# A change to a kernel

A Trainium2 kernel in raw Bass. Each change is traced through the code before it is run; then its result is given, and at the end why.

## The kernel

This version passes the check below. Parts that the changes do not touch are left out, as marked.

~~~python
from contextlib import ExitStack
import concourse.bass as bass
import concourse.mybir as mybir
F32 = mybir.dt.float32
F32R = mybir.dt.float32r
U32 = mybir.dt.uint32
ALU = mybir.AluOpType
ACT = mybir.ActivationFunctionType
AX = mybir.AxisListType
P = 128
EPS = 1e-5
NEG = -1.0e30
# ... lines 13 to 16 left out
        self.sem = ctx.enter_context(nc.semaphore(name))
    def at(self, turn, n=None):
        n = self.per if n is None else n
        return max(turn * (self.per * self.unit) + n * self.unit, 0)
# ... lines 21 to 23 left out
        self.sem = ctx.enter_context(nc.semaphore(name))
# ... lines 25 to 30 left out
def build(nc, t, out):
    x_in = t["L0_attn_x"]
    B, T, C = x_in.shape
    NT = T // P
    KC = C // P
    H, D = t["L0_attn_u"].shape
    HP = H // 2
    E = t["L0_ffn_gate_w"].shape[0]
    F = t["L0_ffn_w1"].shape[2]
# ... lines 40 to 44 left out
    GRP = P // E
    assert (B, T, C, H, D, E, F) == (8, 512, 256, 16, 64, 32, 1024) and GRP == 4
    scratch = lambda name, shape, dt=F32: nc.dram_tensor(name, shape, dt, kind="Internal").ap()
    xnT_hi_d = scratch("xnT_hi_d", (B, P, KC, T))
    xnT_lo_d = scratch("xnT_lo_d", (B, P, KC, T))
    pick_d = scratch("pick_d", (B, E, T))
    x1_d = scratch("x1_d", (B, T, C))
    eo_d = scratch("eo_d", (E, P, C))
    with ExitStack() as whole:
        def sb_in(ctx):
            return lambda name, shape, dt=F32: ctx.enter_context(nc.sbuf_tensor(name, shape, dt))
        def banks(ctx, n, name):
            return [ctx.enter_context(nc.psum_tensor(f"{name}{i}", [P, 512], F32)) for i in range(n)]
        sb = sb_in(whole)
        ident = sb("ident", [P, P])
        merged = sb("merged", [P, KC, E, B])
        half = sb("half", [P, 16])
# ... lines 62 to 80 left out
def attention_constants(g, ctx):
    KC, HP, NT, T, C, H, D = (g[k] for k in ("KC", "HP", "NT", "T", "C", "H", "D"))
    sb = g["sb_in"](ctx)
    W = 3 * P + 2
    return dict(
        W=W,
# ... lines 87 to 94 left out
    KC, C, HC, M1, NB = (g[k] for k in ("KC", "C", "HC", "M1", "NB"))
    sb = g["sb_in"](ctx)
# ... lines 97 to 107 left out
def route_tokens(nc, t, g):
    B, T, C, NT, KC, E, H, D = (g[k] for k in ("B", "T", "C", "NT", "KC", "E", "H", "D"))
    ident, merged, half = g["ident"], g["merged"], g["half"]
    xnT_hi_d, xnT_lo_d, pick_d = g["xnT_hi_d"], g["xnT_lo_d"], g["pick_d"]
# ... lines 112 to 114 left out
    with ExitStack() as ctx:
        sb = g["sb_in"](ctx)
# ... lines 117 to 126 left out
        xT_hi = sb("xT_hi", [P, KC, T], F32R)
        xT_lo = sb("xT_lo", [P, KC, T], F32R)
# ... lines 129 to 133 left out
        den = sb("den", [E, 1])
# ... lines 135 to 150 left out
        ev = lambda name, per, unit=1: Signal(ctx, nc, name, per, unit)
# ... lines 152 to 160 left out
        xT_done, logits_done, exp_done = ev("xT_done", 2), ev("logits_done", 1), ev("exp_done", 1)
# ... lines 162 to 173 left out
        with nc.Block() as block:
# ... lines 175 to 177 left out
                    eng.dma_start(x[u][:, :, :], t["L0_attn_x"][b].rearrange("(n p) c -> p n c", p=P)).then_inc(load[u].sem, load[u].unit)
# ... lines 179 to 214 left out
            def _(eng):
# ... lines 216 to 226 left out
                def gate(b):
                    eng.wait_ge(logits_done.sem, logits_done.at(b - 1))
                    for k in range(KC):
                        eng.wait_ge(xT_done.sem, xT_done.at(b, k + 1))
                        m = eng.matmul(bL[0:E, :], gateT[:, k, :], xT[:, k, :], start=(k == 0), stop=(k == KC - 1))
                    m.then_inc(pe_gate.sem, pe_gate.unit)
# ... lines 233 to 255 left out
                def last(b, i, u):
# ... lines 257 to 260 left out
            def _(eng):
# ... lines 262 to 273 left out
                def exp(b):
                    eng.wait_ge(nmax_done.sem, nmax_done.at(b))
                    eng.wait_ge(pick_done.sem, pick_done.at(b - 1))
                    eng.activation(expd[:, :], logits[:, :], ACT.Exp, bias=nmax[:, 0:1],
                                                 accum_out=den[:, 0:1]).then_inc(exp_done.sem, exp_done.unit)
# ... lines 279 to 297 left out
                def last(b, i, u):
# ... lines 299 to 333 left out
            def _(eng):
# ... lines 335 to 343 left out
                def norm(b, i, u):
                    eng.wait_ge(rstd_done.sem, rstd_done.at(b))
                    eng.wait_ge(pe_merged.sem, pe_merged.at(b - 2))
                    for n in range(NT):
                        eng.tensor_scalar(xn[u][:, n, :], x[u][:, n, :], mv[:, n, 0:1], rstd[:, n:n + 1],
                                                       ALU.subtract, ALU.mult).then_inc(xn_done.sem, xn_done.unit)
# ... lines 350 to 400 left out
                def last(b, i, u):
# ... lines 402 to 431 left out
def attend(nc, t, g):
    B, T, C, NT, KC, H, D, HP, E, F, GRP = (g[k] for k in (
        "B", "T", "C", "NT", "KC", "H", "D", "HP", "E", "F", "GRP"))
    merged, eo_d = g["merged"], g["eo_d"]
    FW = F // GRP
    NF = FW // P
    NTURN = B * HP
    assert E * 2 == NTURN
    ident = g["ident"]
    xnT_hi_d, xnT_lo_d, x1_d = g["xnT_hi_d"], g["xnT_lo_d"], g["x1_d"]
    w_hi, w_lo, w_proj, mask, pos, omega, q_scale, W = (g[k] for k in (
        "w_hi", "w_lo", "w_proj", "mask", "pos", "omega", "q_scale", "W"))
    off = [P * c * (c + 1) // 2 for c in range(NT + 1)]
    offT = [0, 512, 896, 1152, 1280]
    segT = ((0, 512), (512, 896), (896, 1280))
# ... lines 447 to 454 stand in the diff
        rs = sb("rs", [P, NT, 4])
        gl = sb("gl", [P, NT, 2])
        ge = sb("ge", [P, NT, 2])
        gp = sb("gp", [P, NT, 2])
        qkn = sb("qkn", [P, NT, 4 * D])
        slope32 = sb("slope32", [P, NT, 2])
        shift32 = sb("shift32", [P, NT, 2])
        ag = sb("ag", [P, NT, AG], F32R)
        qT = sb("qT", [P, T])
        kT = sb("kT", [P, T])
# ... lines 465 to 497 stand in the diff
        raw_A, squared, r0_done, gate_exp = ev("raw_A", NT - 1), ev("squared", 1), ev("r0_done", 2), ev("gate_exp", 2)
        kT_done, kaug_done, exp_done = ev("kT_done", 1), ev("kaug_done", 1), ev("p_exp", 8)
        pt0_A, pt1_A, y_done, hid_done = ev("pt0_A", 2), ev("pt1_A", 2), ev("y_done", 1), ev("hid_done", 1)
        raw_D, ssd, newton, norm_done = ev("raw_D", 1), ev("ssd", 2), ev("newton", 3), ev("norm_done", 1)
        gate_in, gate_g, qT_done, maxed = ev("gate_in", 2), ev("gate_g", 1), ev("qT_done", 1), ev("maxed", 8)
# ... lines 503 to 509 stand in the diff
        with nc.Block() as block:
# ... lines 511 to 526 stand in the diff
                load_xT(0)
                load_w1(0)
                for name, src in (
# ... lines 530 to 535 left out
                    ("rb", t["L1_ffn_router_b"].partition_broadcast(P)),
                ):
                    eng.dma_start(g[name][:], src).then_inc(g["l1_load"], 16)
# ... lines 539 to 558 stand in the diff
            @block.tensor
# ... lines 560 to 565 stand in the diff
                    elif n == 2:
                        eng.wait_ge(raw_D.sem, raw_D.at(j))
                    else:
                        eng.wait_ge(raw_A.sem, raw_A.at(j, 1))
# ... lines 570 to 607 stand in the diff
                def turn_p(s, h, i):
                    chunks, pe_p = ((0,), (1,), (2, 3))[i], (pe_p0, pe_p1)[h]
                    at = 0
# ... lines 611 to 734 stand in the diff
                def square(j):
                    eng.wait_ge(raw_A.sem, raw_A.at(j))
                    eng.wait_ge(raw_D.sem, raw_D.at(j))
                    eng.wait_ge(ssd.sem, ssd.at(j - 1, 1))
                    eng.activation(sq[:, :, :], raw[:, j % 2, :, 0:2 * P], ACT.Square).then_inc(squared.sem, 1)
                def rsqrt(j):
                    eng.wait_ge(ssd.sem, ssd.at(j))
                    eng.activation(lnv[:, :], ss[:, :], ACT.Ln).then_inc(r0_done.sem, 1)
                    eng.wait_ge(newton.sem, newton.at(j - 1))
                    eng.wait_ge(r0_done.sem, r0_done.at(j, 1))
                    eng.activation(r0[:, :], lnv[:, :], ACT.Exp, scale=-0.5).then_inc(r0_done.sem, 1)
                def gate(j):
                    eng.wait_ge(gate_in.sem, gate_in.at(j))
                    eng.wait_ge(gate_g.sem, gate_g.at(j - 1))
                    eng.activation(ge[:, :, :], ge[:, :, :], ACT.Exp).then_inc(gate_exp.sem, 1)
                    eng.wait_ge(gate_exp.sem, gate_exp.at(j, 1))
                    eng.activation(gp[:, :, :], ge[:, :, :], ACT.Ln, bias=1.0).then_inc(gate_exp.sem, 1)
                def copy_k(j):
                    eng.wait_ge(pe_s.sem, pe_s.at(j - 1))
                    eng.wait_ge(pe_t.sem, pe_t.at(j, 2))
                    eng.activation(kT[:, :], bR[1][:, :], ACT.Copy).then_inc(kT_done.sem, 1)
                def copy_aug(j):
                    eng.wait_ge(pe_t.sem, pe_t.at(j, 3))
                    if j == 0:
# ... lines 759 to 770 stand in the diff
                    pe_p, done = (pe_p0, pe_p1)[h], (pt0_A, pt1_A)[h]
                    if h == 0 and i == 0:
                        eng.wait_ge(pe_y.sem, pe_y.at(s - 1))
                    eng.wait_ge(pe_p.sem, pe_p.at(s, i + 1))
                    x, y = segT[i]
                    eng.activation(probT[h][:, x:y], bR[i][:, 0:y - x], ACT.Copy).then_inc(done.sem, 1)
                def copy_y(s):
                    eng.wait_ge(pe_o.sem, pe_o.at(s // HP - 1))
# ... lines 779 to 829 stand in the diff
                    eng.wait_ge(squared.sem, squared.at(j))
                    eng.tensor_reduce(ss[:, :], sq[:, :, :].rearrange("p n (i d) -> p (n i) d", d=D), AX.X,
                                      ALU.add).then_inc(ssd.sem, 1)
                    eng.wait_ge(ssd.sem, ssd.at(j, 1))
                    eng.tensor_scalar(ss[:, :], ss[:, :], 1.0 / D, EPS, ALU.mult, ALU.add).then_inc(ssd.sem, 1)
                def newton_step(j):
                    eng.wait_ge(r0_done.sem, r0_done.at(j))
                    eng.scalar_tensor_tensor(nw[:, :], r0[:, :], -0.5, r0[:, :], ALU.mult, ALU.mult).then_inc(newton.sem, 1)
                    eng.wait_ge(newton.sem, newton.at(j, 1))
                    eng.tensor_tensor(nw[:, :], nw[:, :], ss[:, :], ALU.mult).then_inc(newton.sem, 1)
                    eng.wait_ge(newton.sem, newton.at(j, 2))
                    eng.scalar_tensor_tensor(rs[:, :, :].rearrange("p n i -> p (n i)"), nw[:, :], 1.5,
                                             r0[:, :], ALU.add, ALU.mult).then_inc(newton.sem, 1)
                def gate_input(j):
# ... lines 844 to 850 left out
                def gate(j):
                    eng.wait_ge(gate_exp.sem, gate_exp.at(j))
                    eng.scalar_tensor_tensor(gl[:, :, :], gl[:, :, :], 0.0, gp[:, :, :], ALU.max, ALU.add).then_inc(gate_g.sem, 1)
                def norm(j):
                    eng.wait_ge(pe_t.sem, pe_t.at(j - 1, 2))
                    eng.tensor_tensor(
                        qkn[:, :, :].rearrange("p n (i d) -> p n i d", d=D),
                        raw[:, j % 2, :, 0:2 * P].rearrange("p n (i d) -> p n i d", d=D),
                        rs[:, :, :].unsqueeze(3).to_broadcast([P, NT, 4, D]), ALU.mult).then_inc(norm_done.sem, 1)
                def copy_q(j):
                    eng.wait_ge(pe_s.sem, pe_s.at(j - 1))
# ... lines 862 to 887 stand in the diff
                        eng.wait_ge(pe_y.sem, pe_y.at(s - 1))
                    eng.wait_ge(pe_p.sem, pe_p.at(s, 2))
                    x, y = segT[1]
                    eng.tensor_copy(probT[h][:, x:y], bR[1][:, 0:y - x]).then_inc(done.sem, 1)
                def copy_hidden(m):
# ... lines 893 to 902 stand in the diff
                        eng.wait_ge(pe_o.sem, pe_o.at(b, n + 1))
                        eng.tensor_tensor(xr[:, n, :], bQ[n % 2][:, 0:C], xr[:, n, :], ALU.add).then_inc(o_done.sem, 1)
                take_raw(0)
# ... lines 906 to 957 stand in the diff
                    half = qaug32[h:h + D, :]
                    eng.wait_ge(consts.sem, consts.at(0, 3 + 2 * i))
                    eng.affine_select(out=half, in_=half, compare_op=ALU.is_ge, fill=1.0, base=1, pattern=[[0, T]],
                                      channel_multiplier=-1).then_inc(consts.sem, 1)
                    eng.wait_ge(consts.sem, consts.at(0, 4 + 2 * i))
                    eng.affine_select(out=half, in_=half, compare_op=ALU.is_ge, fill=0.0, base=3, pattern=[[0, T]],
                                      channel_multiplier=-1).then_inc(consts.sem, 1)
                eng.wait_ge(consts.sem, consts.at(0, 7))
                eng.memset(slope32[:, :, :], 0.0).then_inc(consts.sem, 1)
                def augment(j):
# ... lines 968 to 976 left out
                    eng.tensor_copy(ag[:, :, 0:AG:D], slope32[:, :, :]).then_inc(aug_done.sem, 1)
                    eng.wait_ge(aug_done.sem, aug_done.at(j, 3))
                    eng.tensor_tensor(ag[:, :, 1:AG:D], slope32[:, :, :], ag[:, :, 0:AG:D].bitcast(F32),
                                      ALU.subtract).then_inc(aug_done.sem, 1)
                    eng.tensor_copy(ag[:, :, 2:AG:D], shift32[:, :, :]).then_inc(aug_done.sem, 1)
                    eng.wait_ge(aug_done.sem, aug_done.at(j, 5))
                    eng.tensor_tensor(ag[:, :, 3:AG:D], shift32[:, :, :], ag[:, :, 2:AG:D].bitcast(F32),
                                      ALU.subtract).then_inc(aug_done.sem, 1)
# ... lines 985 to 1010 stand in the diff
    ident, half, pick_d, x1_d, eo_d = g["ident"], g["half"], g["pick_d"], g["x1_d"], g["eo_d"]
    w1n, w2n, wk, m1n, m2n, rn, rb, backT, b1 = (g[k] for k in (
        "w1n", "w2n", "wk", "m1n", "m2n", "rn", "rb", "backT", "b1"))
    with ExitStack() as ctx:
        sb = g["sb_in"](ctx)
# ... lines 1016 to 1024 left out
        with ExitStack() as c2:
# ... lines 1026 to 1041 left out
            def filled(n):
                dst, width, srcs = jobs[n]
                rows, cols = dst[0].shape[0], width * len(srcs or (0,) * KC)
# ... lines 1045 to 1047 left out
            with nc.Block() as block:
# ... lines 1049 to 1061 left out
                def _(eng):
                    for n, (dst, width, srcs) in enumerate(jobs):
# ... lines 1064 to 1071 left out
                        else:
                            for i, src in enumerate(srcs):
                                rows, cols = src.shape
# ... lines 1075 to 1095 left out
        xr = sb("xr3", [P, NT, C])
        x1 = sb("x1", [P, 2, NT, C])
        xT_hi = sb("xT3_hi", [P, 2, KC, T], F32R)
        xT_lo = sb("xT3_lo", [P, 2, KC, T], F32R)
        shutT = sb("shutT", [NB, 2, T], F32R)
        pick4 = sb("pick4", [P, T])
        eo = sb("eo3", [P, C])
# ... lines 1103 to 1121 left out
        ev = lambda name, per, unit=1: Signal(ctx, nc, name, per, unit)
# ... lines 1123 to 1132 left out
        with nc.Block() as block:
# ... lines 1134 to 1162 left out
            def _(eng):
                def add(b):
# ... lines 1165 to 1233 left out
                def first():
# ... lines 1235 to 1249 left out
                def last(b):
# ... lines 1251 to 1255 left out
            def _(eng):
# ... lines 1257 to 1278 left out
                def last(b):
# ... lines 1280 to 1291 left out
            def _(eng):
                def norm(b):
# ... lines 1294 to 1396 left out
~~~

## The check

Each version is built for the chip and then run in the instruction-level simulator with its race detector on. The run must end, and the outputs must be finite and agree with the reference within bounds. A version can fail by a data race, a semaphore race, a deadlock, NaN or inf, wrong values, a read of memory that it has not written, or a refusal by the build. The simulator fills memory that was never written with NaN and refuses most reads of bytes that still belong to an earlier tile.

## Change 1, to the kernel above

~~~diff
--- before.py
+++ after.py
@@ -447,8 +447,8 @@
     AG = D + 4
     with ExitStack() as ctx:
         sb = g["sb_in"](ctx)
-        xT_hi = sb("cT_hi", [P, KC, T], F32R)
-        xT_lo = sb("cT_lo", [P, KC, T], F32R)
+        xT_hi = sb("cT_hi", [P, 2, KC, T], F32R)
+        xT_lo = sb("cT_lo", [P, 2, KC, T], F32R)
         raw = sb("raw", [P, 2, NT, W])
         sq = sb("sq", [P, NT, 2 * P])
         ss = sb("ssq", [P, NT * 4])
@@ -465,33 +465,37 @@
         kaug = sb("kaug", [P, T], F32R)
         qaug32 = sb("qaug32", [P, T])
         qaug = sb("qaug", [P, T], F32R)
-        v = sb("v", [P, NT, P])
-        prob = [sb(f"prob{h}", [P, off[NT]]) for h in range(2)]
+        v = sb("v", [P, 3, NT, P])
+        prob = [[sb(f"prob{u}{h}", [P, off[NT]]) for h in range(2)] for u in range(2)]
         probT = [sb(f"probT{h}", [P, off[NT]]) for h in range(2)]
         low = sb("low", [P, 2 * NT])
         den = sb("dens", [P, 2 * NT])
         rec = sb("rec", [P, 2 * NT])
         yT = sb("yT", [P, HP, T])
         xr = sb("xr", [P, NT, C])
-        v_ring = sb("v_ring", [P, 2, NT, P])
         lnv = sb("lnv", [P, NT * 4])
         r0 = sb("r0", [P, NT * 4])
         nw = sb("nw", [P, NT * 4])
         w1 = sb("w1", [P, KC, F])
-        w1b = sb("w1b", [1, F])
+        bias1 = sb("bias1", [P, FW])
         w2 = sb("w2", [P, GRP * NF, C])
-        w2b = sb("w2b", [1, C])
+        bias2 = sb("bias2", [P, C])
         tok = sb("tok", [P, KC, E])
-        one = sb("one", [1, E])
         hid = sb("hid", [P, FW])
         hidT = sb("hidT", [P, NF, P])
         eo = sb("eo", [P, C])
         bank = g["banks"](ctx, 8, "at")
         bQ, bR, bS = bank[0:2], bank[2:5], bank[5:8]
         bY = bR[2]
+        bX = bS[0]
+        order = [(c, h) for c in reversed(range(NT)) for h in range(2)]
+        place = {(3, 0): (0, 0), (3, 1): (1, 0), (2, 0): (2, 0), (2, 1): (0, 0),
+                 (1, 0): (1, 0), (1, 1): (2, 0), (0, 0): (1, 2 * P), (0, 1): (2, 2 * P)}
         ev = lambda name, per, unit=1: Signal(ctx, nc, name, per, unit)
-        xT_load, xr_load, xr_store = ev("xT_load", 2, 16), ev("xr_load", 1, 16), ev("xr_store", 1, 16)
-        w1_load, w2_load, eo_store = ev("w1_load", 2, 16), ev("w2_load", 2, 16), ev("eo_store", 1, 16)
+        xr_load, xr_store = ev("xr_load", 1, 16), ev("xr_store", 1, 16)
+        xT_load = [ev(f"xT_load{u}", 2, 16) for u in range(2)]
+        w1_load, w2_load, eo_store = ev("w1_load", 1, 16), ev("w2_load", 1, 16), ev("eo_store", 1, 16)
+        bias1_load, bias2_load, biased = ev("bias1_load", GRP, 16), ev("bias2_load", 1, 16), ev("biased", 1)
         pe_q, pe_t, pe_s, pe_y, pe_o = ev("pe_q", NT), ev("pe_t", 3), ev("pe_s", 8), ev("pe_y", 1), ev("pe_o", 4)
         pe_p0, pe_p1 = ev("pe_p0", 3), ev("pe_p1", 3)
         pe_h, pe_hT, pe_eo = ev("pe_h", 1), ev("pe_hT", 1), ev("pe_eo", 1)
@@ -503,7 +507,7 @@
         rec_done, p_done, pt0_D, pt1_D = ev("rec_done", 2), ev("p_done", 2), ev("pt0_D", 1), ev("pt1_D", 1)
         o_done, hidT_done, eo_done = ev("o_done", 4), ev("hidT_done", 1), ev("eo_done", 1)
         qaug_done = ev("qaug_done", 1)
-        aug_done, v_taken, v_done = ev("aug_done", 6), ev("v_taken", 1), ev("v_done", 1)
+        aug_done, v_done = ev("aug_done", 6), ev("v_done", 1)
         consts, tok_done = ev("consts", 8), ev("tok_done", 1)
         def first_of(s):
             return s % 2 == 1, (s - 1) // 2
@@ -511,16 +515,23 @@
             @block.sync
             def _(eng):
                 def load_xT(b):
-                    eng.dma_start(xT_hi[:, :, :].bitcast(F32), xnT_hi_d[b]).then_inc(xT_load.sem, 16)
-                    eng.dma_start(xT_lo[:, :, :].bitcast(F32), xnT_lo_d[b]).then_inc(xT_load.sem, 16)
+                    eng.wait_ge(pe_q.sem, pe_q.at((b - 1) * HP - 1))
+                    eng.dma_start(xT_hi[:, b % 2, :, :].bitcast(F32), xnT_hi_d[b]).then_inc(xT_load[b % 2].sem, 16)
+                    eng.dma_start(xT_lo[:, b % 2, :, :].bitcast(F32), xnT_lo_d[b]).then_inc(xT_load[b % 2].sem, 16)
                 def load_w1(m):
                     eng.wait_ge(pe_h.sem, pe_h.at(m - 1))
                     eng.dma_start(w1[:, :, :], t["L0_ffn_w1"][m, 0:C, :].rearrange("(k p) f -> p k f", p=P)).then_inc(w1_load.sem, 16)
-                    eng.dma_start(w1b[:, :], t["L0_ffn_w1"][m, C:C + 1, :]).then_inc(w1_load.sem, 16)
+                    eng.wait_ge(biased.sem, biased.at(m - 1))
+                    for j in range(GRP):
+                        eng.dma_start(bias1[j * E:(j + 1) * E, :], t["L0_ffn_w1"][m, C, j * FW:(j + 1) * FW].partition_broadcast(E)).then_inc(
+                            bias1_load.sem, 16)
                 def load_w2(m):
                     eng.wait_ge(pe_eo.sem, pe_eo.at(m - 1))
                     eng.dma_start(w2[:, :, :], t["L0_ffn_w2"][m, 0:F, :].rearrange("(j p) c -> p j c", p=P)).then_inc(w2_load.sem, 16)
-                    eng.dma_start(w2b[:, :], t["L0_ffn_w2"][m, F:F + 1, :]).then_inc(w2_load.sem, 16)
+                    eng.wait_ge(eo_done.sem, eo_done.at(m - 1))
+                    if m == 0:
+                        eng.wait_ge(consts.sem, consts.at(0, 2))
+                    eng.dma_start(bias2[0:E, :], t["L0_ffn_w2"][m, F, :].partition_broadcast(E)).then_inc(bias2_load.sem, 16)
                 def store_eo(m):
                     eng.wait_ge(eo_done.sem, eo_done.at(m))
                     eng.dma_start(eo_d[m], eo[:, :]).then_inc(eo_store.sem, 16)
@@ -539,20 +550,24 @@
                 eng.dma_start(g["backT"][g["M1"]:g["M1"] + 1, :], t["L1_ffn_b2"].unsqueeze(0)).then_inc(g["l1_load"], 16)
                 with nc.allow_non_contiguous_dma(reason="1024 biases, once"):
                     eng.dma_start(g["b1"][:, :], t["L1_ffn_b1"].rearrange("(h p) -> p h", p=P)).then_inc(g["l1_load"], 16)
-                for b in range(B):
-                    eng.wait_ge(xr_store.sem, xr_store.at(b - 1))
-                    eng.dma_start(xr[:, :, :], t["L0_attn_x"][b].rearrange("(n p) c -> p n c", p=P)).then_inc(xr_load.sem, 16)
-                    for i in range(HP // 2):
-                        m = b * (HP // 2) + i
+                load_xT(1)
+                for s in range(1, NTURN + 1):
+                    first, m = first_of(s)
+                    b = s // HP
+                    if first:
                         load_w2(m)
-                        if i == HP // 2 - 2 and b < B - 1:
-                            eng.wait_ge(pe_q.sem, pe_q.at(b * HP + HP - 1))
-                            load_xT(b + 1)
                         if m + 1 < E:
                             load_w1(m + 1)
+                        if s % HP == 1:
+                            eng.wait_ge(xr_store.sem, xr_store.at(b - 1))
+                            eng.dma_start(xr[:, :, :], t["L0_attn_x"][b].rearrange("(n p) c -> p n c", p=P)).then_inc(xr_load.sem, 16)
+                    else:
+                        if s % HP == HP - 2 and b + 2 < B:
+                            load_xT(b + 2)
                         store_eo(m)
-                    eng.wait_ge(o_done.sem, o_done.at(b))
-                    eng.dma_start(x1_d[b].rearrange("(n p) c -> p n c", p=P), xr[:, :, :]).then_inc(xr_store.sem, 16)
+                        if s % HP == 0:
+                            eng.wait_ge(o_done.sem, o_done.at(b - 1))
+                            eng.dma_start(x1_d[b - 1].rearrange("(n p) c -> p n c", p=P), xr[:, :, :]).then_inc(xr_store.sem, 16)
                 eng.wait_ge(xr_store.sem, xr_store.at(B - 1))
                 eng.wait_ge(eo_store.sem, eo_store.at(E - 1))
                 eng.wait_ge(g["l1_load"], 9 * 16)
@@ -560,6 +575,7 @@
             def _(eng):
                 def project(j, n):
                     if n == 0:
+                        eng.wait_ge(xT_load[(j // HP) % 2].sem, xT_load[(j // HP) % 2].at(j // HP // 2))
                         eng.wait_ge(raw_A.sem, raw_A.at(j - 1, 2))
                     elif n == 1:
                         eng.wait_ge(raw_A.sem, raw_A.at(j - 1, 3))
@@ -570,38 +586,50 @@
                     start = True
                     for k in range(KC):
                         for a, w in ((xT_lo, w_hi), (xT_hi, w_lo), (xT_hi, w_hi)):
-                            m = eng.matmul(bQ[n % 2][:, 0:W], a[:, k, n * P:(n + 1) * P], w[:, k, j % HP, :],
+                            m = eng.matmul(bQ[n % 2][:, 0:W], a[:, (j // HP) % 2, k, n * P:(n + 1) * P], w[:, k, j % HP, :],
                                            start=start, stop=(k == KC - 1 and a is xT_hi and w is w_hi))
                             start = False
                     m.then_inc(pe_q.sem, 1)
-                def scores(s, c):
+                def scores(c):
                     for h in range(2):
-                        i = 2 * c + h
-                        if i == 0:
-                            eng.wait_ge(maxed.sem, maxed.at(s - 1))
-                        elif i >= 3:
-                            eng.wait_ge(maxed.sem, maxed.at(s, i - 2))
+                        i, at = place[c, h]
                         rows = slice(h * D, (h + 1) * D)
-                        eng.matmul(bS[i % 3][:, 0:(c + 1) * P], qT[rows, c * P:(c + 1) * P], kT[rows, 0:(c + 1) * P],
+                        eng.matmul(bS[i][:, at:at + (c + 1) * P], qT[rows, c * P:(c + 1) * P], kT[rows, 0:(c + 1) * P],
                                    start=True, stop=False)
                     for h in range(2):
-                        i = 2 * c + h
+                        i, at = place[c, h]
                         rows = slice(h * D, (h + 1) * D)
-                        m = eng.matmul(bS[i % 3][:, 0:(c + 1) * P], qaug[rows, c * P:(c + 1) * P],
+                        m = eng.matmul(bS[i][:, at:at + (c + 1) * P], qaug[rows, c * P:(c + 1) * P],
                                        kaug[rows, 0:(c + 1) * P], start=False, stop=True)
                         m.then_inc(pe_s.sem, 1)
-                def turn_qk(j):
+                def scores_3(s):
+                    eng.wait_ge(maxed.sem, maxed.at(s - 1))
+                    if s > 1:
+                        first, m = first_of(s - 1)
+                        if first:
+                            eng.wait_ge(biased.sem, biased.at(m))
+                        else:
+                            eng.wait_ge(eo_done.sem, eo_done.at(m))
+                    scores(3)
+                def scores_2(s):
+                    eng.wait_ge(maxed.sem, maxed.at(s, 1))
+                    scores(2)
+                def scores_10(s):
+                    eng.wait_ge(maxed.sem, maxed.at(s, 3))
+                    scores(1)
+                    scores(0)
+                def turn_q(j):
                     eng.wait_ge(norm_done.sem, norm_done.at(j))
-                    eng.wait_ge(pt0_A.sem, pt0_A.at(j - 1, 1))
                     for n in range(NT):
                         m = eng.transpose(bR[0][:, n * P:(n + 1) * P], qkn[:, n, 0:P], ident[:, :])
                     m.then_inc(pe_t.sem, 1)
-                    eng.wait_ge(pt0_D.sem, pt0_D.at(j - 1))
+                def turn_k(j):
                     for n in range(NT):
                         m = eng.transpose(bR[1][:, n * P:(n + 1) * P], qkn[:, n, P:2 * P], ident[:, :])
                     m.then_inc(pe_t.sem, 1)
+                def turn_aug(j):
                     eng.wait_ge(aug_done.sem, aug_done.at(j))
-                    eng.wait_ge(pt0_A.sem, pt0_A.at(j - 1, 2))
+                    eng.wait_ge(y_done.sem, y_done.at(j - 2))
                     for n in range(NT):
                         m = eng.transpose(bR[2][0:AG, n * P:(n + 1) * P], ag[:, n, :].bitcast(F32), ident[:, :])
                     m.then_inc(pe_t.sem, 1)
@@ -611,124 +639,121 @@
                     for kc in chunks:
                         for c in range(kc, NT):
                             m = eng.transpose(bR[i][:, at:at + P],
-                                              prob[h][:, off[c] + kc * P:off[c] + (kc + 1) * P], ident[:, :])
+                                              prob[s % 2][h][:, off[c] + kc * P:off[c] + (kc + 1) * P], ident[:, :])
                             at += P
                     m.then_inc(pe_p.sem, 1)
                 def turn_p0(s):
                     eng.wait_ge(p_done.sem, p_done.at(s, 1))
-                    turn_p(s, 0, 0)
-                    turn_p(s, 0, 1)
-                    eng.wait_ge(y_done.sem, y_done.at(s - 1))
-                    turn_p(s, 0, 2)
+                    for i in range(3):
+                        turn_p(s, 0, i)
                 def turn_p1(s):
                     eng.wait_ge(p_done.sem, p_done.at(s, 2))
-                    if s + 1 == NTURN:
-                        eng.wait_ge(pt0_A.sem, pt0_A.at(s))
-                        eng.wait_ge(pt0_D.sem, pt0_D.at(s))
-                    eng.wait_ge(qT_done.sem, qT_done.at(min(s + 1, NTURN - 1)))
+                    eng.wait_ge(pt0_A.sem, pt0_A.at(s, 1))
                     turn_p(s, 1, 0)
-                    eng.wait_ge(kT_done.sem, kT_done.at(min(s + 1, NTURN - 1)))
+                    eng.wait_ge(pt0_D.sem, pt0_D.at(s))
                     turn_p(s, 1, 1)
-                    eng.wait_ge(kaug_done.sem, kaug_done.at(min(s + 1, NTURN - 1)))
+                    eng.wait_ge(pt0_A.sem, pt0_A.at(s, 2))
                     turn_p(s, 1, 2)
                 def values(s):
+                    eng.wait_ge(v_done.sem, v_done.at(s))
+                    eng.wait_ge(pt1_D.sem, pt1_D.at(s))
                     eng.wait_ge(pt1_A.sem, pt1_A.at(s))
-                    eng.wait_ge(pt1_D.sem, pt1_D.at(s))
-                    eng.wait_ge(v_done.sem, v_done.at(s))
                     for kc in range(NT):
                         for h in range(2):
-                            m = eng.matmul(bY[h * D:(h + 1) * D, kc * P:T], v[:, kc, h * D:(h + 1) * D],
+                            m = eng.matmul(bY[h * D:(h + 1) * D, kc * P:T], v[:, s % 3, kc, h * D:(h + 1) * D],
                                            probT[h][:, offT[kc]:offT[kc + 1]], start=(kc == 0), stop=(kc == NT - 1))
                     m.then_inc(pe_y.sem, 1)
                 def hidden(m, s):
-                    eng.wait_ge(raw_A.sem, raw_A.at(min(s + 2, NTURN - 1), 2))
+                    eng.wait_ge(maxed.sem, maxed.at(s, 4))
                     eng.wait_ge(tok_done.sem, tok_done.at(m))
                     eng.wait_ge(w1_load.sem, w1_load.at(m))
-                    for k in range(KC + 1):
+                    for k in range(KC):
                         for j in range(GRP):
-                            o = bQ[0][j * E:(j + 1) * E, 0:FW]
-                            if k < KC:
-                                p = eng.matmul(o, tok[:, k, :], w1[:, k, j * FW:(j + 1) * FW], start=(k == 0), stop=False)
-                            else:
-                                p = eng.matmul(o, one[:, :], w1b[:, j * FW:(j + 1) * FW], start=False, stop=True,
-                                               tile_position=(0, j * E))
+                            p = eng.matmul(bX[j * E:(j + 1) * E, 0:FW], tok[:, k, :], w1[:, k, j * FW:(j + 1) * FW],
+                                           start=(k == 0), stop=(k == KC - 1))
                     p.then_inc(pe_h.sem, 1)
                 def turn_hidden(m, s):
-                    eng.wait_ge(raw_A.sem, raw_A.at(min(s + 2, NTURN - 1), 3))
+                    if s < NTURN:
+                        eng.wait_ge(maxed.sem, maxed.at(s, 4))
                     eng.wait_ge(hid_done.sem, hid_done.at(m))
                     for f in range(NF):
-                        p = eng.transpose(bQ[1][:, f * P:(f + 1) * P], hid[:, f * P:(f + 1) * P], ident[:, :])
+                        p = eng.transpose(bX[:, f * P:(f + 1) * P], hid[:, f * P:(f + 1) * P], ident[:, :])
                     p.then_inc(pe_hT.sem, 1)
                 def expert_output(m):
                     eng.wait_ge(hidT_done.sem, hidT_done.at(m))
                     eng.wait_ge(w2_load.sem, w2_load.at(m))
                     for f in range(NF):
                         for j in range(GRP):
-                            eng.matmul(bQ[0][j * E:(j + 1) * E, 0:C], hidT[:, f, j * E:(j + 1) * E],
-                                       w2[:, j * NF + f, :], start=(f == 0), stop=(f == NF - 1 and j > 0))
-                    p = eng.matmul(bQ[0][0:E, 0:C], one[:, :], w2b[:, :], start=False, stop=True, tile_position=(0, 0))
+                            p = eng.matmul(bX[j * E:(j + 1) * E, 0:C], hidT[:, f, j * E:(j + 1) * E],
+                                           w2[:, j * NF + f, :], start=(f == 0), stop=(f == NF - 1))
                     p.then_inc(pe_eo.sem, 1)
-                def output(b, m, j):
-                    eng.wait_ge(raw_A.sem, raw_A.at(min(j, NTURN - 1)))
-                    eng.wait_ge(eo_done.sem, eo_done.at(m))
+                def output(b):
+                    last = min(b * HP + HP + 2, NTURN - 1)
                     eng.wait_ge(y_done.sem, y_done.at(b * HP + HP - 1))
                     for n in range(NT):
-                        if n >= 2:
+                        if n < 2:
+                            eng.wait_ge(raw_A.sem, raw_A.at(last, n + 2))
+                        else:
                             eng.wait_ge(o_done.sem, o_done.at(b, n - 1))
                         for h in range(HP):
                             m = eng.matmul(bQ[n % 2][:, 0:C], yT[:, h, n * P:(n + 1) * P], w_proj[:, h, :],
                                            start=(h == 0), stop=(h == HP - 1))
                         m.then_inc(pe_o.sem, 1)
-                eng.wait_ge(xT_load.sem, xT_load.at(0))
                 for j in range(2):
                     for n in range(NT):
                         project(j, n)
-                turn_qk(0)
+                turn_q(0)
+                turn_k(0)
+                turn_aug(0)
                 eng.wait_ge(consts.sem, consts.at(0))
                 eng.wait_ge(qaug_done.sem, qaug_done.at(0))
-                for s in range(NTURN):
+                for s in range(NTURN + 1):
                     first, m = first_of(s)
-                    eng.wait_ge(qT_done.sem, qT_done.at(s))
-                    eng.wait_ge(kT_done.sem, kT_done.at(s))
-                    eng.wait_ge(kaug_done.sem, kaug_done.at(s))
-                    for c in range(NT):
-                        scores(s, c)
-                        if s + 2 < NTURN:
-                            if c == 0:
-                                if (s + 2) % HP == 0:
-                                    eng.wait_ge(xT_load.sem, xT_load.at((s + 2) // HP))
-                                if s > 0:
-                                    eng.wait_ge(o_done.sem, o_done.at((s - 1) // HP - 1))
-                                    if first:
-                                        eng.wait_ge(eo_done.sem, eo_done.at(m - 1))
-                                    else:
-                                        eng.wait_ge(hid_done.sem, hid_done.at(m))
-                            project(s + 2, c)
+                    if s < NTURN:
+                        eng.wait_ge(qT_done.sem, qT_done.at(s))
+                        eng.wait_ge(kT_done.sem, kT_done.at(s))
+                        eng.wait_ge(kaug_done.sem, kaug_done.at(s))
+                        scores_3(s)
+                    else:
+                        eng.wait_ge(y_done.sem, y_done.at(s - 2))
                     if s > 0:
-                        values(s - 1)
+                        turn_p0(s - 1)
+                    if s + 2 < NTURN:
+                        eng.wait_ge(o_done.sem, o_done.at((s - 1) // HP - 1))
+                        project(s + 2, 0)
+                    if s < NTURN:
+                        scores_2(s)
+                    if s > 0:
+                        turn_p1(s - 1)
+                    if s + 2 < NTURN:
+                        project(s + 2, 1)
+                    if s < NTURN:
+                        scores_10(s)
+                    if s > 0:
                         if first:
                             hidden(m, s)
                         else:
                             turn_hidden(m, s)
-                    turn_p0(s)
+                        values(s - 1)
+                    if s + 2 < NTURN:
+                        project(s + 2, 2)
                     if s + 1 < NTURN:
-                        turn_qk(s + 1)
+                        turn_q(s + 1)
+                        turn_k(s + 1)
+                        turn_aug(s + 1)
                     if s > 0 and not first:
                         expert_output(m)
-                    turn_p1(s)
+                    if s + 2 < NTURN:
+                        project(s + 2, 3)
                     if s > 0 and s % HP == 0:
-                        output(s // HP - 1, m, s + 2)
-                values(NTURN - 1)
-                turn_hidden(E - 1, NTURN)
-                expert_output(E - 1)
-                output(B - 1, E - 1, NTURN)
+                        output(s // HP - 1)
             @block.scalar
             def _(eng):
                 eng.preload_act_table_set("natural_log_exp_and_others")
                 def take_raw(j, n):
                     eng.wait_ge(pe_q.sem, pe_q.at(j, n + 1))
                     if n == 1:
-                        eng.wait_ge(v_taken.sem, v_taken.at(j - 2))
+                        eng.wait_ge(v_done.sem, v_done.at(j - 2))
                         eng.wait_ge(norm_done.sem, norm_done.at(j - 2))
                         eng.wait_ge(gate_in.sem, gate_in.at(j - 2))
                     eng.activation(raw[:, j % 2, n, :], bQ[n % 2][:, 0:W], ACT.Copy).then_inc(raw_A.sem, 1)
@@ -759,12 +784,12 @@
                         eng.wait_ge(consts.sem, consts.at(0))
                     eng.activation(kaug[0:AG, :], bR[2][0:AG, :], ACT.Copy).then_inc(kaug_done.sem, 1)
                 def exps(s, c):
-                    if c == 0:
+                    if c == NT - 1:
                         eng.wait_ge(rec_done.sem, rec_done.at(s - 1))
                     for h in range(2):
-                        i = 2 * c + h
+                        i = order.index((c, h))
                         eng.wait_ge(maxed.sem, maxed.at(s, i + 1))
-                        sl = prob[h][:, off[c]:off[c + 1]]
+                        sl = prob[s % 2][h][:, off[c]:off[c + 1]]
                         eng.activation(sl, sl, ACT.Exp, scale=-1.0, bias=low[:, i:i + 1],
                                        accum_out=den[:, i:i + 1]).then_inc(exp_done.sem, 1)
                 def copy_p(s, h, i):
@@ -779,51 +804,58 @@
                     eng.wait_ge(pe_y.sem, pe_y.at(s))
                     eng.activation(yT[:, s % HP, :], bY[:, :], ACT.Copy).then_inc(y_done.sem, 1)
                 def gelu(m):
-                    eng.wait_ge(pe_h.sem, pe_h.at(m))
-                    eng.wait_ge(pe_hT.sem, pe_hT.at(m - 1))
-                    eng.activation(hid[:, :], bQ[0][:, 0:FW], ACT.Gelu).then_inc(hid_done.sem, 1)
+                    eng.wait_ge(biased.sem, biased.at(m))
+                    eng.activation(hid[:, :], hid[:, :], ACT.Gelu).then_inc(hid_done.sem, 1)
                     eng.preload_act_table_set("natural_log_exp_and_others")
-                for n in range(1, NT):
-                    take_raw(0, n)
-                square(0)
-                rsqrt(0)
-                gate(0)
-                for n in range(1, NT):
-                    take_raw(1, n)
-                square(1)
+                for j in range(2):
+                    for n in range(1, NT):
+                        take_raw(j, n)
+                    if j == 0:
+                        square(0)
+                        rsqrt(0)
+                        gate(0)
                 copy_k(0)
                 copy_aug(0)
-                rsqrt(1)
-                gate(1)
-                for s in range(NTURN):
+                for s in range(NTURN + 1):
                     first, m = first_of(s)
-                    for c in range(NT):
-                        exps(s, c)
-                        if s + 2 < NTURN and c < NT - 1:
-                            take_raw(s + 2, c + 1)
+                    if s + 1 < NTURN:
+                        square(s + 1)
+                    if s > 0 and not first:
+                        gelu(m)
+                    if s > 0:
+                        copy_p(s - 1, 0, 0)
+                        copy_p(s - 1, 0, 2)
+                    if s < NTURN:
+                        exps(s, 3)
+                    if s + 1 < NTURN:
+                        rsqrt(s + 1)
+                    if s < NTURN:
+                        exps(s, 2)
+                    if s > 0:
+                        copy_p(s - 1, 1, 0)
+                        copy_p(s - 1, 1, 2)
+                    if s + 1 < NTURN:
+                        gate(s + 1)
                     if s + 2 < NTURN:
-                        square(s + 2)
+                        take_raw(s + 2, 1)
+                    if s < NTURN:
+                        exps(s, 1)
                     if s > 0:
                         copy_y(s - 1)
-                    copy_p(s, 0, 0)
-                    copy_p(s, 0, 2)
+                    if s < NTURN:
+                        exps(s, 0)
                     if s + 2 < NTURN:
-                        rsqrt(s + 2)
+                        take_raw(s + 2, 2)
                     if s + 1 < NTURN:
                         copy_k(s + 1)
                         copy_aug(s + 1)
-                    if first:
-                        gelu(m)
-                    copy_p(s, 1, 0)
-                    copy_p(s, 1, 2)
                     if s + 2 < NTURN:
-                        gate(s + 2)
-                copy_y(NTURN - 1)
+                        take_raw(s + 2, 3)
             @block.vector
             def _(eng):
                 def take_raw(j):
                     eng.wait_ge(pe_q.sem, pe_q.at(j, 1))
-                    eng.wait_ge(v_taken.sem, v_taken.at(j - 2))
+                    eng.wait_ge(v_done.sem, v_done.at(j - 2))
                     eng.wait_ge(squared.sem, squared.at(j - 2))
                     eng.tensor_copy(raw[:, j % 2, 0, :], bQ[0][:, 0:W]).then_inc(raw_D.sem, 1)
                 def mean_square(j):
@@ -862,26 +894,28 @@
                     eng.wait_ge(pe_t.sem, pe_t.at(j, 1))
                     eng.tensor_scalar(qT[:, :], bR[0][:, :], q_scale[:, 0:1], None, ALU.mult).then_inc(qT_done.sem, 1)
                 def lows(s, c):
-                    if c == 0:
-                        eng.wait_ge(pe_p1.sem, pe_p1.at(s - 1))
+                    if c == NT - 1:
+                        eng.wait_ge(pe_p1.sem, pe_p1.at(s - 2))
                         eng.wait_ge(exp_done.sem, exp_done.at(s - 1))
                     for h in range(2):
-                        i = 2 * c + h
-                        eng.wait_ge(pe_s.sem, pe_s.at(s, i + 1))
+                        i, at = place[c, h]
+                        k = order.index((c, h))
+                        eng.wait_ge(pe_s.sem, pe_s.at(s, 8 if c < 2 else k + 1))
                         eng.tensor_tensor_reduce(
-                            out=prob[h][:, off[c]:off[c + 1]], in0=bS[i % 3][:, 0:(c + 1) * P],
+                            out=prob[s % 2][h][:, off[c]:off[c + 1]], in0=bS[i][:, at:at + (c + 1) * P],
                             in1=mask[:, (NT - 1 - c) * P:T], scale=-1.0, scalar=-LOWEST, op0=ALU.add, op1=ALU.min,
-                            accum_out=low[:, i:i + 1]).then_inc(maxed.sem, 1)
-                def divide(s, c0, c1, n):
-                    eng.wait_ge(exp_done.sem, exp_done.at(s, 2 * c1))
-                    eng.reciprocal(rec[:, 2 * c0:2 * c1], den[:, 2 * c0:2 * c1]).then_inc(rec_done.sem, 1)
-                    eng.wait_ge(rec_done.sem, rec_done.at(s, n))
-                    for c in range(c0, c1):
-                        for h in range(2):
-                            sl = prob[h][:, off[c]:off[c + 1]]
-                            p = eng.tensor_scalar(sl, sl, rec[:, 2 * c + h:2 * c + h + 1], None, ALU.mult)
-                            if c == NT - 1:
-                                p.then_inc(p_done.sem, 1)
+                            accum_out=low[:, k:k + 1]).then_inc(maxed.sem, 1)
+                def divide(s, half):
+                    eng.wait_ge(exp_done.sem, exp_done.at(s, 4 * half + 4))
+                    eng.reciprocal(rec[:, 4 * half:4 * half + 4], den[:, 4 * half:4 * half + 4]).then_inc(rec_done.sem, 1)
+                    eng.wait_ge(rec_done.sem, rec_done.at(s, half + 1))
+                    for h in range(2):
+                        for c in ((3, 2), (1, 0))[half]:
+                            k = order.index((c, h))
+                            sl = prob[s % 2][h][:, off[c]:off[c + 1]]
+                            p = eng.tensor_scalar(sl, sl, rec[:, k:k + 1], None, ALU.mult)
+                        if half == 1:
+                            p.then_inc(p_done.sem, 1)
                 def copy_p(s, h):
                     pe_p, done = (pe_p0, pe_p1)[h], (pt0_D, pt1_D)[h]
                     if h == 0:
@@ -893,10 +927,20 @@
                     eng.wait_ge(pe_hT.sem, pe_hT.at(m))
                     eng.wait_ge(pe_eo.sem, pe_eo.at(m - 1))
                     eng.tensor_copy(hidT[:, :, :], bQ[1][:, 0:FW].rearrange("p (f q) -> p f q", f=NF)).then_inc(hidT_done.sem, 1)
+                def add_bias(m):
+                    eng.wait_ge(bias1_load.sem, bias1_load.at(m))
+                    eng.wait_ge(pe_h.sem, pe_h.at(m))
+                    eng.wait_ge(pe_hT.sem, pe_hT.at(m - 1))
+                    eng.tensor_tensor(hid[:, :], bX[:, 0:FW], bias1[:, :], ALU.add).then_inc(biased.sem, 1)
+                def copy_hidden(m):
+                    eng.wait_ge(pe_hT.sem, pe_hT.at(m))
+                    eng.wait_ge(pe_eo.sem, pe_eo.at(m - 1))
+                    eng.tensor_copy(hidT[:, :, :], bX[:, 0:FW].rearrange("p (f q) -> p f q", f=NF)).then_inc(hidT_done.sem, 1)
                 def copy_expert_output(m):
                     eng.wait_ge(pe_eo.sem, pe_eo.at(m))
                     eng.wait_ge(eo_store.sem, eo_store.at(m - 1))
-                    eng.tensor_copy(eo[:, :], bQ[0][:, 0:C]).then_inc(eo_done.sem, 1)
+                    eng.wait_ge(bias2_load.sem, bias2_load.at(m))
+                    eng.tensor_tensor(eo[:, :], bX[:, 0:C], bias2[:, :], ALU.add).then_inc(eo_done.sem, 1)
                 def output(b):
                     eng.wait_ge(xr_load.sem, xr_load.at(b))
                     for n in range(NT):
@@ -906,52 +950,55 @@
                 mean_square(0)
                 newton_step(0)
                 gate_input(0)
+                norm(0)
                 gate(0)
-                norm(0)
                 take_raw(1)
                 eng.wait_ge(consts.sem, consts.at(0))
                 eng.tensor_copy(qaug[:, :], qaug32[:, :]).then_inc(qaug_done.sem, 1)
                 copy_q(0)
-                mean_square(1)
-                newton_step(1)
-                gate_input(1)
-                for s in range(NTURN):
+                for s in range(NTURN + 1):
                     first, m = first_of(s)
-                    lows(s, 0)
+                    if s < NTURN:
+                        lows(s, 3)
+                    if s > 0:
+                        copy_p(s - 1, 0)
                     if s + 2 < NTURN:
                         take_raw(s + 2)
-                    lows(s, 1)
                     if s + 1 < NTURN:
+                        mean_square(s + 1)
+                    if s < NTURN:
+                        lows(s, 2)
+                    if s > 0:
+                        copy_p(s - 1, 1)
+                    if s + 1 < NTURN:
+                        newton_step(s + 1)
+                        gate_input(s + 1)
+                        norm(s + 1)
                         gate(s + 1)
-                        norm(s + 1)
-                    lows(s, 2)
-                    lows(s, 3)
-                    divide(s, 0, 3, 1)
-                    divide(s, 3, 4, 2)
-                    if s + 2 < NTURN:
-                        mean_square(s + 2)
-                    if s > 0 and not first:
-                        copy_hidden(m)
-                    copy_p(s, 0)
+                    if s < NTURN:
+                        lows(s, 1)
+                        lows(s, 0)
+                    if s > 0:
+                        if first:
+                            add_bias(m)
+                        else:
+                            copy_hidden(m)
+                    if s < NTURN:
+                        divide(s, 0)
                     if s + 1 < NTURN:
                         copy_q(s + 1)
-                    if s + 2 < NTURN:
-                        newton_step(s + 2)
-                        gate_input(s + 2)
+                    if s < NTURN:
+                        divide(s, 1)
                     if s > 0 and not first:
                         copy_expert_output(m)
-                    copy_p(s, 1)
                     if s > 0 and s % HP == 0:
                         output(s // HP - 1)
-                copy_hidden(E - 1)
-                copy_expert_output(E - 1)
-                output(B - 1)
             @block.gpsimd
             def _(eng):
                 eng.iota(qaug32[:, :], pattern=[[-1, T]], base=T // 2, channel_multiplier=0,
                          allow_small_or_imprecise_dtypes=True).then_inc(consts.sem, 1)
                 eng.memset(tok[:, :, :], 0.0)
-                eng.memset(one[:, :], 1.0).then_inc(consts.sem, 1)
+                eng.memset(bias2[:, :], 0.0).then_inc(consts.sem, 1)
                 eng.memset(ag[:, :, :].bitcast(F32), 0.0)
                 eng.memset(kaug[:, :].bitcast(F32), 0.0).then_inc(consts.sem, 1)
                 for i, h in enumerate(range(0, P, D)):
@@ -985,26 +1032,21 @@
                 def take_v(j):
                     eng.wait_ge(raw_A.sem, raw_A.at(j))
                     eng.wait_ge(raw_D.sem, raw_D.at(j))
-                    eng.wait_ge(v_done.sem, v_done.at(j - 2))
-                    eng.tensor_copy(v_ring[:, j % 2, :, :], raw[:, j % 2, :, 2 * P:3 * P]).then_inc(v_taken.sem, 1)
+                    eng.wait_ge(pe_y.sem, pe_y.at(j - 3))
+                    eng.tensor_copy(v[:, j % 3, :, :], raw[:, j % 2, :, 2 * P:3 * P]).then_inc(v_done.sem, 1)
                 def take_tokens(m):
                     eng.wait_ge(pe_h.sem, pe_h.at(m - 1))
                     eng.tensor_copy(tok[:, :, 0:B], merged[:, :, m, :]).then_inc(tok_done.sem, 1)
                 eng.wait_ge(consts.sem, consts.at(0))
                 augment(0)
-                for j in range(2):
-                    take_v(j)
+                take_v(0)
                 for s in range(NTURN):
                     first, m = first_of(s)
                     if first:
                         take_tokens(m)
                     if s + 1 < NTURN:
+                        take_v(s + 1)
                         augment(s + 1)
-                    eng.wait_ge(v_taken.sem, v_taken.at(s))
-                    eng.wait_ge(pe_y.sem, pe_y.at(s - 1))
-                    eng.tensor_copy(v[:, :, :], v_ring[:, s % 2, :, :]).then_inc(v_done.sem, 1)
-                    if s + 2 < NTURN:
-                        take_v(s + 2)
 def second_layer(nc, t, out, g):
     B, T, C, NT, KC, E, NB, HC, M1, TOPK, GRP, F = (g[k] for k in (
         "B", "T", "C", "NT", "KC", "E", "NB", "HC", "M1", "TOPK", "GRP", "F"))
~~~

### Trace

1. Hunks, in order.
- Allocation: `xT_hi`/`xT_lo` get two slots, `v` three, `prob` two sets. `v_ring`, `w1b`, `w2b`, `one` go; `bias1`, `bias2` come. `bX = bS[0]`, `order` and `place` remap banks. `xT_load` is split in two, `w1_load`/`w2_load` become per 1, `v_taken` goes.
- Sync: load functions, and a loop over s = 1..64.
- Tensor: `project` takes an xT slot; the scores are split in three; `turn_qk` is split; expert work moves from `bQ` to `bX`; the loop runs over 65 trips.
- Scalar and vector: `v_done` replaces `v_taken`, `exps`/`lows`/`divide` use new indices, `add_bias` is added, `norm` moves before `gate`, the loops are skewed.
- Gpsimd: `bias2` memset, `take_v` straight into a three-slot `v`.

2. Space, bytes per partition. Growth: xT 8192, prob 10240, v against v_ring 0, bias1 +1024, w1b −4096, bias2 against w2b 0, one −128: net +15232. Printed tensors: attend about 127.9 K bytes; `w_hi`/`w_lo` 2·(2·8·386·4) = 49408; `w_proj` 8192; mask 2048; ident, merged and half 2624. That is about 190200 of the about 208 KiB that the Trainium skill's SBUF page leaves after descriptor scratch. The layer-one constants (`w1n`, `w2n`, `wk`, ...) have their shapes in left-out lines, so no total can be formed. Open, with roughly 22 KB to spare for them.

3. Score banks. `place` puts (3,0) in bank 0, (3,1) in 1, (2,0) in 2, (2,1) in 0, (1,0) and (0,0) in 1, (1,1) and (0,1) in 2, the last of each pair at column 256. Widths 256 and 128 fit in 512. Does `start=True` for (0,0) spoil (1,0)? The PSUM page says it clears bits, not data, and (1,0) has already had its `stop=True`. Does a read of (1,0) collide with writes of (0,0)? `lows` waits `pe_s.at(s, 8 if c < 2 else k + 1)`, so all writes are done. `scores_2` reuses bank 0 after `maxed.at(s, 1)`; bank 2 is free since `maxed.at(s - 1)`. `scores_10` reuses banks 1 and 2 after maxed 3, when (3,1) and (2,0) have been read. Row tiles 0 and 64 never share an open bank: bank 1 takes h=0 and bank 2 h=1 in the last two chunks.

4. Expert work in bank 0. `hidden` waits `maxed.at(s, 4)`, which covers (2,1), the last reader. The next write is `scores_3(s + 1)`, which waits `biased.at(m)` after an odd s and `eo_done.at(m)` after an even one. Trip 1: s−1 = 0 had no expert work, and `if s > 1` skips it. Trip 64: `turn_hidden(31)` waits `hid_done.at(31)`, which follows `biased.at(31)`. Within an even trip, `expert_output` waits `hidT_done`. No overlap remains.

5. Biases. `bias1[j*E:(j+1)*E]` gets columns j·256 of row C, the value that the ones-matmul added in each group. `bias2` rows 0..31 get the bias, the others 0, matching the old add at `tile_position=(0, 0)`. Who writes rows 32..127 before `eo`? The memset raises `consts` to 2, sync waits `consts.at(0, 2)` before the DMA, and vector waits `bias2_load`. The wait is carried through. Reloads wait `biased.at(m - 1)` and `eo_done.at(m - 1)`. `bias1_load` has four DMAs, and only the full 64 per expert is waited for, as the DMA page requires. Both adds have one PSUM input and one SBUF input: legal on VectorE.

6. The old `copy_hidden`, reading `bQ[1]`, remains in the source. Does it run? The second `def copy_hidden(m)` rebinds the name before the calls, so `bX` is read.

7. xT. `load_xT(b)` waits `pe_q.at((b - 1) * HP - 1)`. For b=2 that is turn 7, the last reader of slot 0, projected in trip 5; the load is issued at s=6. `project(16, 0)` in trip 14 waits `xT_load[0]` at 64. All waits for 32 precede `pe_q` of turn 7, so no count can be met by the wrong load. For b=1 nothing is waited on but the earlier block; its closing lines are left out.

8. v and raw. `take_v(j)` writes slot j%3 after `pe_y.at(j - 3)`, so the old reader is done. `raw` slot j%2 is rewritten after `v_done.at(j - 2)` by both engines; scalar also waits `norm_done` and `gate_in`, while vector waits `squared`.

9. Banks bR. `turn_p0(s-1)` overwrites bR[0..2] after `qT_done`, `kT_done`, `kaug_done` of s. `turn_p1` waits pt0_A 1, pt0_D and pt0_A 2 in turn. `values` waits pt1_D and pt1_A before writing `bY`. `turn_q`/`turn_k` for s+1 carry no bank wait of their own; is one missing? `values(s - 1)`, earlier on the same queue, has waited both pt1 signals. `turn_aug(s+1)` waits `y_done.at(s - 1)`. At s=64, `y_done.at(62)` guards bR[2], and `values(62)` guarded the rest.

10. Softmax buffers. `lows(s, 3)` writes `prob[s % 2]` after `pe_p1.at(s - 2)`, and `low` after `exp_done.at(s - 1)`. `low`, `den` and `rec` all use `order.index`. `divide(s, 0)` waits exp 4, covering chunks 3 and 2; `divide(s, 1)` waits 8. `p_done` fires only in the second half, once per h. `den` is guarded by `rec_done.at(s - 1)`.

11. `norm` before `gate`. `norm` reads `rs` and prints no wait on `newton`. Formerly `gate`'s wait on `gate_exp` stood between. The Vector page says a same-engine read-after-write is not safe without a semaphore or an intervening op. `gate_input` now stands between; it has two increments per turn (`ev("gate_in", 2)`), but lines 844 to 850 are left out. At least one other vector op does intervene if both increments come from instructions there. The ordering cannot be proved from print; the suspicion stays small.

12. Deadlock, middle trip s=10 (m=4, even).
- Tensor: scores_3(10) needs maxed(9) and biased(4), both from trip 9; then turn_p0(9) needs p_done(9).
- Scalar: square(11), gelu(4), copies of p(9), exps(10,3), rsqrt(11), which needs vector's mean_square(11). That needs squared(11), already issued, and vector's take_raw(12), fed by project(12,0).
- Vector: lows(10,2) needs scores_2, which needs maxed 1. newton_step needs rsqrt, placed before scalar's exps(10,2). gate(11) needs scalar gate, after copies of p1, which need turn_p1, which needs copies already issued.
- Tensor: project(12,2) needs vector's take; turn_q needs norm; turn_aug needs copy_y(9), which precedes copy_aug on scalar. project(12,3) follows expert_output(4), which needs vector's copy_hidden, issued before divide and copy_q.
No cycle.

13. Ends. Prologue: project(1,2) needs vector's take_raw(1), after gate(0), which needs scalar's gate(0), placed before its take_raw(1,·); project(1,0) needs only turn 0 copies. It runs. Trip 8: `output(0)` waits raw_A of turn 10 at 2 and 3, taken by scalar in trip 8 from projections issued before it. project(11,0) in trip 9 waits `o_done.at(0)`. Trip 64: `last` is 63, y_done(63) comes from scalar's copy_y in that trip, and sync's store waits `o_done.at(7)`. `xr` for b loads at s=8b+1 after `xr_store.at(b - 1)`, issued at s=8b.

14. Weighing. No printed line shows a fault. Among the places that rest on left-out lines are total space (step 2) and the `rs` order (step 11). The riskiest new access is the expert matmul into score bank 0, closed by `eng.wait_ge(maxed.sem, maxed.at(s, 4))` and the `biased`/`eo_done` waits in `scores_3`. The forecast is a pass, with a refusal for space as the chief alternative.

Verdict before the run: it passes the check (chance of passing: 77 in 100).

### Result

The version passed the check. It also gave the right result on a Trainium2 chip.

## Why change 1 passed

A near version failed with a semaphore race:

~~~text
SemaphoreRace: SP (I-995) increments semaphore 137:xT_load from 32 to 48 and is not ordered after PE (I-1463)'s wait for it >= 32, which can be met by SP (I-976) (incremented it to 16), SP (I-977) (incremented it to 32) and also by SP (I-977) (incremented it to 32) and this update: on hardware the wait may pass after either.
~~~

From that version to this one:

~~~diff
--- before.py
+++ after.py
@@ -493,5 +493,6 @@
                  (1, 0): (1, 0), (1, 1): (2, 0), (0, 0): (1, 2 * P), (0, 1): (2, 2 * P)}
         ev = lambda name, per, unit=1: Signal(ctx, nc, name, per, unit)
-        xT_load, xr_load, xr_store = ev("xT_load", 2, 16), ev("xr_load", 1, 16), ev("xr_store", 1, 16)
+        xr_load, xr_store = ev("xr_load", 1, 16), ev("xr_store", 1, 16)
+        xT_load = [ev(f"xT_load{u}", 2, 16) for u in range(2)]
         w1_load, w2_load, eo_store = ev("w1_load", 1, 16), ev("w2_load", 1, 16), ev("eo_store", 1, 16)
         bias1_load, bias2_load, biased = ev("bias1_load", GRP, 16), ev("bias2_load", 1, 16), ev("biased", 1)
@@ -516,6 +517,6 @@
                 def load_xT(b):
                     eng.wait_ge(pe_q.sem, pe_q.at((b - 1) * HP - 1))
-                    eng.dma_start(xT_hi[:, b % 2, :, :].bitcast(F32), xnT_hi_d[b]).then_inc(xT_load.sem, 16)
-                    eng.dma_start(xT_lo[:, b % 2, :, :].bitcast(F32), xnT_lo_d[b]).then_inc(xT_load.sem, 16)
+                    eng.dma_start(xT_hi[:, b % 2, :, :].bitcast(F32), xnT_hi_d[b]).then_inc(xT_load[b % 2].sem, 16)
+                    eng.dma_start(xT_lo[:, b % 2, :, :].bitcast(F32), xnT_lo_d[b]).then_inc(xT_load[b % 2].sem, 16)
                 def load_w1(m):
                     eng.wait_ge(pe_h.sem, pe_h.at(m - 1))
@@ -575,5 +576,5 @@
                 def project(j, n):
                     if n == 0:
-                        eng.wait_ge(xT_load.sem, xT_load.at(j // HP))
+                        eng.wait_ge(xT_load[(j // HP) % 2].sem, xT_load[(j // HP) % 2].at(j // HP // 2))
                         eng.wait_ge(raw_A.sem, raw_A.at(j - 1, 2))
                     elif n == 1:
~~~

The easiest break is the new prefetch. `load_xT(1)` is issued with no earlier projection to wait for, because `pe_q.at((b - 1) * HP - 1)` with b=1 gives 0. The loads of batches 0 and 1 can therefore be in flight together.

In the near version both raised one `xT_load`. The wait of `project(0, 0)` for 32 was meant for two loads of batch 0. The message says that an update from 32 to 48 is not ordered after the wait: the wait may be met with that later update's help. That it is the first DMA of `load_xT(1)` is likely from the count. The DMA page gives the same rule: one semaphore per in-flight slot, since a later DMA's early completions can fill the count. The near version on a chip: not run.

Here `xT_load[b % 2]` separates the slots. Slot 0 gets its third and fourth increments only from `load_xT(2)`, which waits for `pe_q.at(7)` = 32. PE reaches that after every wait of turns 0 to 7 for 32. Slot 1 is held likewise by `pe_q.at(15)`.

In the kernel before the change, `load_xT(b + 1)` came only after `pe_q.at(b * HP + HP - 1)`, so one semaphore sufficed.

The trace in hindsight. The forecast was right. Step 7 decided it: it took the load of batch 2, the second into slot 0, tied it to `pe_q` of turn 7, and noted that the waits for 32 come first. Step 14 instead named the expert matmul into bank 0 as riskiest; its guards recount correctly.

The growth of 15232 bytes and the 127936 bytes of attend tensors recount.

Step 2 rested on guessed shapes of `w_hi`, `w_lo`, `w_proj` and `mask` and on left-out constants; the build settles that they fit. Step 11 rested on left-out `gate_input`; the simulator accepted the `rs` order and the chip run gave the right result, but which line orders it is not printed.

To carry over. When a load is double-buffered so that two fills can be in flight, check that no wait's count can be reached with the other fill's increments: give each slot its own semaphore and let its next fill wait for work issued after the earlier wait; for the count alone, it is also enough that the next fill's increments come after those which the earlier wait counted.
